# A change to a kernel

A Trainium2 kernel in raw Bass. Each change is traced through the code before it is run; then its result is given, and at the end why.

## The inputs

The reference program's inputs, by name, type and shape:

~~~text
x: float32 [4, 256, 256]
ctx_512: float32 [4, 256, 64]
g_xattn: float32 [2]
g_ffn: float32 [2]
L0_xattn_Wq: float32 [64, 64]
L0_xattn_Wk: float32 [64, 64]
L0_xattn_gamma_raw: float32 []
L0_ffn_gate_w: float32 [64, 256]
L0_ffn_w13: float32 [64, 256, 256]
L0_ffn_w2: float32 [64, 256, 128]
L1_xattn_Wq: float32 [256, 256]
L1_xattn_Wkv_expand: float32 [512, 64]
L1_xattn_Wout: float32 [256, 256]
L1_ffn_gate_w: float32 [8, 256]
L1_ffn_w_gate: float32 [8, 128, 256]
L1_ffn_w_up: float32 [8, 128, 256]
L1_ffn_w_down: float32 [8, 256, 128]
L1_ffn_sh_gate: float32 [256, 256]
L1_ffn_sh_up: float32 [256, 256]
L1_ffn_sh_down: float32 [256, 256]
L1_ffn_se_gate_w: float32 [1, 256]
~~~

## The kernel

This version passes the check below. Parts that the changes do not touch are left out, as marked.

~~~python
from contextlib import ExitStack
import concourse.bass as bass
from concourse import mybir
F32 = mybir.dt.float32
BF16 = mybir.dt.bfloat16
I32 = mybir.dt.int32
F32R = mybir.dt.float32r
ACT = mybir.ActivationFunctionType
ALU = mybir.AluOpType
AX = mybir.AxisListType
ds = bass.ds
P = 128
B, N, D = 4, 256, 256
DC = 64
T = B * N
TT = T // P
BT = N // P
KC = D // P
E0, TOP0 = 64, 8
I0 = 128
CAP = 192
SP_ = CAP // 2
SLOTS = E0 * CAP
# ... lines 24 to 29 left out
NH, HD = 16, 16
HP = 32
HG, GH = NH * HP // P, P // HP
HS = 64
UNITS = NH * HS // P
# ... lines 35 to 40 left out
LOWEST = -3.0e38
POW_AT = 2
SIM_SCALE = 1.0 / 16.0
HEAD_SCALE = HD ** -0.5
# ... lines 45 to 47 left out
    def done(self, ins):
        self.n += 1
        ins.then_inc(self.sem, 1)
    def wait(self, behind=0):
        self.eng.wait_ge(self.sem, self.n - behind)
# ... lines 53 to 56 left out
def gated_block(nc, xs, ys, x, ctxT, raw, wqk0, gate0, wexp, wq1, wk1, wv1, wo1, gate1, wgu1, wd1, spread, cf, cb, out):
    with ExitStack() as ctx:
        def sb(name, shape, dt=F32):
            return ctx.enter_context(nc.sbuf_tensor(name, shape, dt))
        def sem(name):
            return ctx.enter_context(nc.semaphore(name))
# ... lines 63 to 69 left out
        WO1 = sb("WO1", [P, KC, D])
        GATE1 = sb("GATE1", [P, KC, E1 + 1])
        with ExitStack() as early:
            WGU1 = early.enter_context(nc.sbuf_tensor("WGU1", [P, NF, KC, 2, P], F32))
        PP = sb("PP", [P, 2 * GH, N + P])
        XH = sb("XH", [P, KC, N], F32R)
        XL = sb("XL", [P, KC, N], F32R)
        XB3 = sb("XB3", [P, KC * N])
# ... lines 78 to 88 stand in the diff
        MOE = sb("MOE", [P, TT, D])
        K8 = sb("K8", [P, TT, TOP0])
        IDX = sb("IDX", [P, TT, TOP0], I32)
        W8 = sb("W8", [P, TT, TOP0])
        with ExitStack() as early:
            def sb_early(name, shape):
                return early.enter_context(nc.sbuf_tensor(name, shape, F32))
            XNT = sb_early("XNT", [P, KC, T])
# ... lines 97 to 99 left out
            C0M = sb_early("C0M", [P, TT, E0])
            C0X = sb_early("C0X", [P, TT, E0])
            WR = sb_early("WR", [P, RING, 3 * D])
            XE = sb_early("XE", [SP_, XRING, 2, D])
            XTE = sb_early("XTE", [P, 2, KC, CAP])
            SGE = sb_early("SGE", [P, 2, CAP])
            HE = sb_early("HE", [P, 2, CAP])
            OE = sb_early("OE", [SP_, 3, 2, D])
# ... lines 108 to 114 stand in the diff
        WGL = sb("WGL", [P, NF, KC, 2, P], F32R)
        QK = sb("QK", [P, 2, N])
        SIM = sb("SIM", [P, BT, N])
        TH = sb("TH", [P, BT, N])
        WORK = sb("WORK", [P, BT, N])
        TOP = sb("TOP", [P, BT, 8])
        AM = sb("AM", [P, BT, N])
        BASE = sb("BASE", [P, BT, N])
# ... lines 123 to 145 left out
        ODD = GB[:, 1, 0:6, :].rearrange("p (s k) n -> p s (k n)", s=3).rearrange("p s (t n) -> p s t n", t=BT)
        SIMS, THS, BASES = ((first[:, :, :], ODD[:, i, :, :]) for i, first in enumerate((SIM, TH, BASE)))
        CTB = sb("CTB", [DC, N])
        X2, X3, FA, OUT, SG1, H1, XR = BASE, SIM, TH, WORK, AM, XW, QK
        XN3 = EQ.rearrange("p j e -> p (j e)").rearrange("p (t d) -> p t d", t=BT)
        XF = X[:, :, :].rearrange("p t d -> p (t d)")
        OS = XF[:, 0:HG * N].rearrange("p (g n) -> p g n", g=HG)
        ONT = XF[:, HG * N:HG * N + BT * D].rearrange("p (t d) -> p t d", t=BT)
# ... lines 154 to 161 stand in the diff
        TP = sb("TP", [P, BT, 8])
        T8 = sb("T8", [P, BT, 8])
        EG = sb("EG", [P, BT, 16])
        ZP = sb("ZP", [P, 1])
        CM = sb("CM", [P, BT, E1 + 1])
        GS = sb("GS", [P, BT, 8])
        PS = ctx.enter_context(nc.psum_tensor("PS", [P, 8, 512], F32))
        def bank(i, **dims):
            shape = PS[:, i, :]
            return shape
        psQK = PS[:, 0, :].rearrange("p (a n) -> p a n", a=2)
        psS = PS[:, 1, :].rearrange("p (a n) -> p a n", a=2)
        psT = PS[:, 2, :].rearrange("p (a n) -> p a n", a=2)
        psX = PS[:, 3, :].rearrange("p (a n) -> p a n", a=2)
        psL = PS[:, 4, 0:BT * E0].rearrange("p (a n) -> p a n", a=BT)
        psR = PS[:, 5, 0:BT * E0].rearrange("p (a n) -> p a n", a=BT)
        psN = PS[:, 6, 0:E0]
        psXE = [PS[:, i, 0:KC * CAP].rearrange("p (k n) -> p k n", k=KC) for i in range(2)]
        psGE = [PS[:, 2 + i, 0:2 * CAP].rearrange("p (a n) -> p a n", a=2) for i in range(2)]
        psOE = [PS[0:SP_, 4 + i, :].rearrange("p (r n) -> p r n", r=2) for i in range(2)]
        psKc = PS[:, 3, :].rearrange("p (a n) -> p a n", a=2)
        psQc = PS[:, 4, :].rearrange("p (a n) -> p a n", a=2)
# ... lines 184 to 190 stand in the diff
        psNT = PS[:, 2, :].rearrange("p (a n) -> p a n", a=2)
        psY = psV = psX2 = psX3 = PS[:, 4, :].rearrange("p (a n) -> p a n", a=2)
        psG = PS[:, 4, 0:BT * (E1 + 1)].rearrange("p (a n) -> p a n", a=BT)
        psGU = PS[:, 5:7, :].rearrange("p s (a n) -> p s a n", a=2)
        psW = PS[:, 7, :].rearrange("p (a n) -> p a n", a=2)
        names = """loaded_ctx loaded_x loaded_raw loaded_gate0 loaded_l1 tanh_done scalars_done
            projected qk_copied scores_done sim_copied th_ready masked summed xn_ready xn_flipped
            xnt_copied logits_done max_ready exp_done dve_scalar dve_mix act_mix x1_kept
            stats_ready rs_ready coef_ready base_ready var_ready rsx_ready half_set eps_added
# ... lines 200 to 206 stand in the diff
        w_loaded = [sem(f"w_loaded{i}") for i in range(2)]
        wr_loaded = [sem(f"wr_loaded{i}") for i in range(RING)]
        xe_loaded = [sem(f"xe_loaded{i}") for i in range(XRING)]
        oe_stored = [sem(f"oe_stored{i}") for i in range(3)]
        gathered = [[sem(f"gathered{i}_{j}") for j in range(TOP0)] for i in range(BT)]
        def expert_steps(eng, step, first, last):
            for e in first:
                step(0, e)
            with eng.Fori(0, (E0 - 4) // RING) as turn:
# ... lines 216 to 225 left out
        def _(sp):
            sp.dma_start(RAW[:, :], raw.to_broadcast([P, 5])).then_inc(S["loaded_raw"], 16)
            sp.dma_start(CT[:, :], ctxT).then_inc(S["loaded_ctx"], 16)
            sp.dma_start(WQK0[:, :, :], wqk0).then_inc(S["loaded_ctx"], 16)
            sp.dma_start(X[:, :, :], x.rearrange("(t p) d -> p t d", p=P)).then_inc(S["loaded_x"], 16)
            sp.dma_start(CF[:, :], cf).then_inc(S["loaded_gate0"], 16)
            sp.dma_start(GATE0[:, :, :], gate0).then_inc(S["loaded_gate0"], 16)
            sp.dma_start(CB[:, :, :], cb).then_inc(S["loaded_gate0"], 16)
            sp.wait_ge(S["zero_set"], 1)
            for i in range(SLOTS // (8 * P)):
                sp.dma_start(xs[i * 8 * P:(i + 1) * 8 * P, :].rearrange("(p r) d -> p (r d)", p=P), ZERO)\
                  .then_inc(S["zeroed"], 16)
            for dst, src in ((WQ1[:, :, :, :], wq1), (WK1[:, :, :], wk1), (WV1[:, :], wv1), (WO1[:, :, :], wo1),
                             (GATE1[:, :, :], gate1), (SPREADB[:, :, :, :], spread), (WGU1[:, :, :, :, :], wgu1), (WD1[:, :, :], wd1)):
                sp.dma_start(dst, src).then_inc(S["loaded_l1"], 16)
            for i in range(RING):
                sp.dma_start(WR[:, i, :], wexp[i * P:(i + 1) * P, :]).then_inc(wr_loaded[i], 16)
            def load_slots(turn, place):
                e = turn * RING + place
                sp.dma_start(XE[:, place % XRING, :, :], xs[ds(e * CAP, CAP), :].rearrange("(p r) d -> p r d", r=2))\
                  .then_inc(xe_loaded[place % XRING], 16)
            sp.wait_ge(S["scattered"], 16 * TT * TOP0)
            for e in range(XRING):
                load_slots(0, e)
            def step(turn, place):
                e = turn * RING + place
                fixed = isinstance(turn, int)
                if not fixed or e - 1 + XRING < E0:
                    sp.wait_ge(S["xt_flipped"], e)
                    load_slots(turn, place - 1 + XRING)
                if not fixed or 0 <= e - 2 < E0 - RING:
                    sp.wait_ge(S["oe_done"], e - 1)
                    sp.dma_start(WR[:, (place - 2) % RING, :], wexp[ds((e + (RING - 2)) * P, P), :])\
# ... lines 259 to 261 left out
            with sp.Fori(0, 4) as turn:
# ... lines 263 to 266 left out
            for i in range(3):
                sp.wait_ge(oe_stored[i], 16 * len(range(i, E0, 3)))
            sp.sem_inc(S["all_stored"], 1)
            sp.wait_ge(S["flag_ready"], 1)
            with sp.If(sp.value_load(FLAG[0:1, 0:1])):
                sp.wait_ge(S["he_done"], E0)
                for s in range(2):
                    sp.dma_start(WE[:, s, :], wexp[s * P:(s + 1) * P, :]).then_inc(w_loaded[s], 16)
                with sp.Fori(1, E0 // 2) as i:
# ... lines 276 to 284 stand in the diff
            nc.gpsimd.memset(ZERO, 0.0).then_inc(S["zero_set"], 1)
            nc.gpsimd.memset(MINUS_HALF[:, :], -0.5).then_inc(S["half_set"], 1)
            pool.wait_ge(S["half_set"], 1)
            pool.wait_ge(S["stats_ready"], 1)
            nc.gpsimd.tensor_scalar(RSX[:, :, 3:4], MVX[:, :, 1:2], EPS, None, ALU.add).then_inc(S["eps_added"], 1)
            pool.wait_ge(S["eps_added"], 1)
            nc.gpsimd.tensor_tensor(RSX[:, :, 0:1], RSX[:, :, 3:4], MINUS_HALF[:, :].unsqueeze(2), ALU.pow).then_inc(S["rsx_ready"], 1)
            nc.gpsimd.memset(VA[:, :, :, :], 0.0).then_inc(S["pool_set"], 1)
            pool.wait_ge(S["pool_set"], 1)
            nc.gpsimd.memset(VA[:, :, :, HD:HD + 1], 1.0).then_inc(S["pool_set"], 1)
# ... lines 295 to 297 left out
            def norm_scale(b):
# ... lines 299 to 301 left out
                nc.gpsimd.tensor_tensor(RS[:, :, 0:1], RS[:, :, 3:4], MINUS_HALF[:, 0:BT].unsqueeze(2), ALU.pow).then_inc(S["rs_ready"], 1)
            norm_scale(0)
            pool.wait_ge(S["zeroed"], 16 * (SLOTS // (8 * P)))
            for t in range(TT):
                pool.wait_ge(S["xn_ready"], t // BT + 1)
                pool.wait_ge(S["idx_ready"], t // BT + 1)
                for j in range(TOP0):
                    if t % BT == BT - 1 and j == POW_AT and t // BT + 1 < B:
# ... lines 310 to 314 left out
            nc.gpsimd.tensor_copy(CTB[:, :], CT[:, 0:N]).then_inc(S["e_ctx"], 1)
# ... lines 316 to 322 left out
            for b in range(B):
# ... lines 324 to 327 left out
                if b:
                    pool.wait_ge(S["e_v"], b)
                    nc.gpsimd.tensor_copy(CTB[:, :], CT[:, b * N:(b + 1) * N]).then_inc(S["e_ctx"], 1)
        @block.tensor
        def _(pe):
            mm = nc.tensor.matmul
            pe.wait_ge(S["loaded_ctx"], 32)
            def scores(b):
                pe.wait_ge(S["qk_copied"], b)
                for a in range(2):
                    last = mm(psQK[:, a, :], WQK0[:, a, :], CT[:, b * N:(b + 1) * N], start=True, stop=True)
# ... lines 339 to 341 left out
                for t in range(BT):
                    last = mm(psS[:, t, :], QK[:, 0, t * P:(t + 1) * P], QK[:, 1, :], start=True, stop=True)
                last.then_inc(S["scores_done"], 1)
            def mix(b):
                pe.wait_ge(S["base_ready"], b + 1)
                pe.wait_ge(S["x1_kept"], b)
                for t in range(BT):
                    mm(psT[:, t, :], ident, BASES[b % 2][:, t, :], start=True, stop=False)
                    if t == 0:
                        pe.wait_ge(S["masked"], b + 1)
                    mm(psT[:, t, :], ident, AM[:, t, :], start=False, stop=False)
                    for c in range(BT):
                        last = mm(psT[:, t, c * P:(c + 1) * P], AM[:, c, t * P:(t + 1) * P], ident, start=False, stop=(c == BT - 1))
                last.then_inc(S["summed"], 1)
            def logits(b):
                pe.wait_ge(S["xn_ready"], b + 1)
                pe.wait_ge(S["xnt_copied"], b)
                for k in range(KC):
                    for t in range(BT):
                        last = nc.tensor.transpose(psX[:, k, t * P:(t + 1) * P], XNA[:, b * BT + t, k * P:(k + 1) * P], ident)
# ... lines 362 to 365 left out
                for t in range(BT):
                    for k in range(KC):
                        last = mm(psL[:, t, :], XNT[:, k, (b * BT + t) * P:(b * BT + t + 1) * P], GATE0[:, k, :], start=(k == 0), stop=(k == KC - 1))
                last.then_inc(S["logits_done"], 1)
            def ranks(b):
                pe.wait_ge(S["mask_ready"], b + 1)
                pe.wait_ge(S["idx_ready"], b)
                for t in range(BT):
                    n = b * BT + t
                    for m in range(n):
                        mm(psR[:, t, :], onesb, MB[:, m, :], start=(m == 0), stop=False)
                    last = mm(psR[:, t, :], before, MB[:, n, :], start=(n == 0), stop=True)
# ... lines 378 to 381 left out
            for b in range(B):
# ... lines 383 to 385 left out
                if b + 2 < B:
                    scores(b + 2)
            for n in range(TT):
                last = mm(psN, onesb, MB[:, n, :], start=(n == 0), stop=(n == TT - 1))
            last.then_inc(S["counted"], 1)
            def flip(turn, place):
# ... lines 392 to 395 left out
                for k in range(KC):
                    for r in range(2):
                        last = nc.tensor.transpose(psXE[place % 2][:, k, r * SP_:(r + 1) * SP_],
                                                   XE[:, place % XRING, r, k * P:(k + 1) * P], ident[0:SP_, 0:SP_])
                last.then_inc(S["xt_flipped"], 1)
            def gate_up(turn, place):
# ... lines 402 to 407 left out
                for a in range(2):
                    for k in range(KC):
                        last = mm(psGE[place % 2][:, a, :], W13[:, k, a, :], XTE[:, place % 2, k, :], start=(k == 0), stop=(k == KC - 1))
                last.then_inc(S["gue_done"], 1)
            def down_slots(turn, place):
# ... lines 413 to 416 left out
                for r in range(2):
                    last = mm(psOE[place % 2][:, r, :], HE[:, place % 2, r * SP_:(r + 1) * SP_], WR[:, place % RING, 2 * D:3 * D],
# ... lines 419 to 429 left out
            def all_tokens():
                with pe.Fori(0, E0 // 2) as i:
                    for s in range(2):
# ... lines 433 to 435 left out
                        for q in range(2):
                            pe.wait_ge(S["h_done"], (i * 2 + s) * 2 + q)
                            for a in range(2):
                                for k in range(KC):
                                    last = mm(PS[:, a, :], W13[:, k, a, :], XNT[:, k, q * 512:(q + 1) * 512],
# ... lines 441 to 443 left out
                            for t in range(4):
# ... lines 445 to 449 left out
                                mm(PS[:, 4 + t, 0:D], HH[:, q, t * P:(t + 1) * P], W2,
# ... lines 451 to 458 left out
            def spread(dst, part, which):
                for g in range(UNITS):
                    for i in range(2):
                        last = mm(dst[:, g, :], SPREAD[:, which + i, g % (UNITS // KC), :], part[:, i, g // (UNITS // KC), :],
                                  start=(i == 0), stop=(i == 1))
                return last
            def keys(b):
                pe.wait_ge(S["e_ctx"], b + 1)
                for m in range(KC):
                    last = mm(psKc[:, m, :], WK1[:, m, :], CTB[:, :], start=True, stop=True)
                last.then_inc(S["e_k"], 1)
            def spread_keys(b):
                pe.wait_ge(S["e_spread"], 1)
                pe.wait_ge(S["e_lo_k"], b + 1)
                spread(psK, KP, 0).then_inc(S["e_k_spread"], 1)
            def values(b):
                for t in range(BT):
                    last = mm(psV[:, t, :], CTB[:, t * P:(t + 1) * P], WV1[:, :], start=True, stop=True)
                last.then_inc(S["e_v"], 1)
            def down(f, c):
                pe.wait_ge(S["e_h"], f * NF + c + 1)
                pe.wait_ge(S["e_acc"], f * NF + c)
                for t in range(BT):
                    last = mm(psW[:, t, :], H1[:, c % 2, t * P:(t + 1) * P], WD1[:, c, :], start=True, stop=True)
                last.then_inc(S["e_down"], 1)
            def chunk(f, c):
                if c == 0:
                    pe.wait_ge(S["e_xl"], f + 1)
                if c >= 2:
                    pe.wait_ge(S["e_h"], f * NF + c - 1)
                for a in range(2):
                    for k in range(KC):
                        dst = psGU[:, c % 2, a, :]
                        mm(dst, WGH[:, c, k, a, :], XH[:, k, :], start=(k == 0), stop=False)
                        mm(dst, WGH[:, c, k, a, :], XL[:, k, :], start=False, stop=False)
                        last = mm(dst, WGL[:, c, k, a, :], XH[:, k, :], start=False, stop=(k == KC - 1))
# ... lines 495 to 500 stand in the diff
                        chunk(f, c)
                fill(0)
                pe.wait_ge(S["e_xn"], b + 1)
                pe.wait_ge(S["e_va"], b + 1)
                pe.wait_ge(S["e_gmax"], b)
                for k in range(KC):
                    for t in range(BT):
                        last = nc.tensor.transpose(psX2[:, k, t * P:(t + 1) * P], XN[:, t, k * P:(k + 1) * P], ident)
                last.then_inc(S["e_flip"], 1)
                fill(1)
                pe.wait_ge(S["e_xt"], b + 1)
                for m in range(KC):
                    for k in range(KC):
                        last = mm(psQc[:, m, :], WQ1[:, k, m, :], XB[:, k, :], start=(k == 0), stop=(k == KC - 1))
                last.then_inc(S["e_q"], 1)
                fill(2)
                pe.wait_ge(S["e_ks"], b + 1)
                pe.wait_ge(S["e_lo_q"], b + 1)
                spread(psQ, QP, 2).then_inc(S["e_q_spread"], 1)
                fill(3)
                pe.wait_ge(S["e_qs"], b * 4 + 4)
                for u in range(UNITS):
                    if u >= 2:
# ... lines 524 to 543 stand in the diff
                        for j in range(GH):
                            last = mm(psO[j * HP:(j + 1) * HP, g, c * P:N], VA[:, c, g * GH + j, :],
# ... lines 546 to 560 stand in the diff
                fill(8)
                pe.wait_ge(S["e_os"], b + 1)
                for t in range(BT):
                    for g in range(HG):
                        last = nc.tensor.transpose(PS[:, t, g * P:(g + 1) * P], OS[:, g, t * P:(t + 1) * P], ident)
                last.then_inc(S["e_ot"], 1)
                fill(9)
                pe.wait_ge(S["e_ont"], (b + 1) * BT)
                for k in range(KC):
                    for t in range(BT):
                        last = nc.tensor.transpose(psNT[:, k, t * P:(t + 1) * P], ONT[:, t, k * P:(k + 1) * P], ident)
# ... lines 572 to 575 left out
                for t in range(BT):
                    for k in range(KC):
                        last = mm(psY[:, t, :], ON[:, k, t * P:(t + 1) * P], WO1[:, k, :], start=(k == 0), stop=(k == KC - 1))
                last.then_inc(S["e_y"], 1)
                if ahead:
                    keys(b + 1)
                    pe.wait_ge(S["e_x3"], b + 1)
                    values(b + 1)
                    spread_keys(b + 1)
                    pe.wait_ge(S["e_va"], b + 2)
                pe.wait_ge(S["e_xn3"], b + 1)
                for k in range(KC):
                    for t in range(BT):
                        last = nc.tensor.transpose(psX3[:, k, t * P:(t + 1) * P], XN3[:, t, k * P:(k + 1) * P], ident)
                last.then_inc(S["e_flip3"], 1)
                pe.wait_ge(S["e_xt3"], b + 1)
                for t in range(BT):
                    for k in range(KC):
                        last = mm(psG[:, t, :], XB3[:, k * N + t * P:k * N + (t + 1) * P], GATE1[:, k, :], start=(k == 0), stop=(k == KC - 1))
# ... lines 595 to 598 left out
            pe.wait_ge(S["e_zeros"], 1)
            turn(0, None, True)
            pe.wait_ge(S["e_wl"], 2)
            with pe.Fori(0, B - 2) as f:
                turn(f + 1, f, True)
            turn(B - 1, B - 2, False)
            for c in range(NF):
                chunk(B - 1, c)
            down(B - 1, NF - 1)
        @block.scalar
        def _(act):
            A = nc.scalar
            act.wait_ge(S["loaded_raw"], 16)
            A.activation(SC[:, 0:1], RAW[:, 0:1], ACT.Tanh, scale=0.5).then_inc(S["tanh_done"], 1)
            A.activation(SC[:, 1:5], RAW[:, 1:5], ACT.Tanh).then_inc(S["tanh_done"], 1)
            def scores(b):
                act.wait_ge(S["projected"], b + 1)
                A.copy(QK[:, :, :], psQK).then_inc(S["qk_copied"], 1)
# ... lines 617 to 619 left out
                A.mul(SIMS[b % 2], psS, SIM_SCALE).then_inc(S["sim_copied"], 1)
                act.wait_ge(S["sim_copied"], b + 1)
                A.activation(THS[b % 2], SIMS[b % 2], ACT.Tanh, scale=0.5).then_inc(S["act_mix"], 1)
                act.wait_ge(S["act_mix"], b + 1)
                act.wait_ge(S["scalars_done"], 1)
                A.activation(THS[b % 2], THS[b % 2], ACT.Identity, scale=SC[:, 5:6], bias=SC[:, 5:6]).then_inc(S["th_ready"], 1)
            def base(b):
# ... lines 627 to 629 left out
                for t in range(BT):
                    n = b * BT + t
                    last = A.activation(BASES[b % 2][:, t, :], X[:, n, :], ACT.Identity, scale=RSX[:, n, 1:2], bias=RSX[:, n, 2:3])
# ... lines 633 to 637 left out
            for b in range(B):
                act.wait_ge(S["summed"], b + 1)
                A.copy(X1[:, b * BT:(b + 1) * BT, :], psT).then_inc(S["x1_kept"], 1)
                act.wait_ge(S["xn_flipped"], b + 1)
                A.copy(XNT[:, :, b * N:(b + 1) * N], psX).then_inc(S["xnt_copied"], 1)
                act.wait_ge(S["mask_ready"], b + 1)
                for t in range(BT):
                    n = b * BT + t
                    last = A.activation(C0[:, n, :], psL[:, t, :], ACT.Exp, bias=SM[:, n, 0:1], accum_out=SM[:, n, 1:2])
                last.then_inc(S["exp_done"], 1)
                if b + 2 < B:
                    scores(b + 2)
                    base(b + 2)
            A.preload_act_table(ACT.Silu)
            def copy_flipped(turn, place):
# ... lines 653 to 656 left out
                A.copy(XTE[:, place % 2, :, :], psXE[place % 2]).then_inc(S["xt_copied"], 1)
            def step(turn, place):
# ... lines 659 to 664 left out
                A.activation(SGE[:, place % 2, :], psGE[place % 2][:, 0, :], ACT.Silu).then_inc(S["silue_done"], 1)
                if place >= 2:
                    store_slots(turn, place - 2)
            def store_slots(turn, place):
                e = turn * RING + place
                act.wait_ge(S["oe_copied"], e + 1)
                act.dma_start(ys[ds(e * CAP, CAP), :].rearrange("(p r) d -> p r d", r=2), OE[:, place % 3, :, :])\
# ... lines 672 to 676 left out
            def all_tokens():
                with act.Fori(0, E0) as e:
                    for q in range(2):
# ... lines 680 to 682 left out
                        A.activation(SG[:, q, :], PS[:, 0, :], ACT.Silu).then_inc(S["silu_done"], 1)
# ... lines 684 to 686 left out
            act.wait_ge(S["loaded_l1"], 16 * 8)
            act.wait_ge(S["all_stored"], 1)
            act.wait_ge(S["general_done"], 1)
            A.copy(SPREAD[:, :, :, :], SPREADB[:, :, :, :]).then_inc(S["e_spread"], 1)
            def keys_values(b):
                act.wait_ge(S["e_k"], b + 1)
                A.copy(KP[:, 0, :, :], psKc).then_inc(S["e_hi_k"], 1)
                act.wait_ge(S["e_v"], b + 1)
# ... lines 695 to 706 stand in the diff
                        chunk(f, c)
                fill(0)
                act.wait_ge(S["e_flip"], b + 1)
                A.copy(XB[:, :, :], psX2).then_inc(S["e_xt"], 1)
                A.copy(XR[:, :, :], X2[:, :, :]).then_inc(S["e_xr"], 1)
                fill(1)
                act.wait_ge(S["e_q"], b + 1)
                A.copy(QP[:, 0, :, :], psQc).then_inc(S["e_hi_q"], 1)
                fill(2)
                act.wait_ge(S["e_q_spread"], b + 1)
# ... lines 717 to 726 stand in the diff
                for h in range(NH):
                    act.wait_ge(S["e_s2"], b * NH + h + 1)
                    if h >= 2 * GH:
                        act.wait_ge(S["e_av"], b * HG + h // GH - 1)
                    A.activation(PP[:, h % (2 * GH), :], ps2[:, h % 3, 0:N + P], ACT.Exp, scale=HEAD_SCALE).then_inc(S["e_exp"], 1)
                act.wait_ge(S["e_av"], (b + 1) * HG)
                A.copy(OS[:, :, :], psO).then_inc(S["e_os"], 1)
                fill(8)
                fill(9)
                act.wait_ge(S["e_nt"], b + 1)
                A.copy(ON[:, :, :], psNT).then_inc(S["e_on"], 1)
# ... lines 738 to 741 left out
                A.copy(XB3[:, :], PS[:, 4, :]).then_inc(S["e_xt3"], 1)
                act.wait_ge(S["e_xt3"], b + 1)
                A.copy(XH.rearrange("p k n -> p (k n)"), XB3[:, :]).then_inc(S["e_xh"], 1)
                act.wait_ge(S["e_gmax"], b + 1)
                for t in range(BT):
                    A.activation(EG[:, t, 0:E1], G14[:, t, 0:E1], ACT.Exp, bias=GS[:, t, 0:1])
                A.activation(EG[:, :, E1:E1 + 1], GS[:, :, 2:3], ACT.Exp, scale=-1.0)
                for t in range(BT):
                    last = A.activation(EG[:, t, E1 + 1:E1 + 2], TP[:, t, 1:2], ACT.Exp, bias=GS[:, t, 0:1])
# ... lines 751 to 757 stand in the diff
            turn(0, None, True)
            with act.Fori(0, B - 2) as f:
                turn(f + 1, f, True)
            turn(B - 1, B - 2, False)
            for c in range(NF):
                chunk(B - 1, c)
        @block.vector
        def _(dve):
# ... lines 766 to 777 left out
            def norm_stats(st, src, ST, MV, RS):
                tiles = ST.shape[1]
                for t in range(tiles):
                    st.done(V.bn_stats(ST[:, t, :], src(t)))
# ... lines 782 to 797 left out
            def norm(st, src, dst):
                norm_stats(st, lambda t: src[:, t, :], ST, MV, RS)
                for t in range(BT):
                    last = V.tensor_scalar(dst[:, t, :], src[:, t, :], MV[:, t, 0:1], RS[:, t, 0:1], ALU.subtract, ALU.mult)
                return last
            st = Steps(dve, S["dve_mix"])
            def top_rounds(b, first, last):
                for r in range(first, last):
                    src = SIMS[b % 2] if r == 0 else WORK
                    for t in range(BT):
                        if r:
                            st.wait(1)
                        st.done(V.max(TOP[:, t, :], src[:, t, :]))
                    if r < ROUNDS - 1:
                        for t in range(BT):
                            st.wait(1)
                            st.done(V.match_replace(WORK[:, t, :], TOP[:, t, :], src[:, t, :], LOWEST))
# ... lines 815 to 853 left out
            def mix_norm(b):
                dve.wait_ge(S["var_ready"], b + 1)
                dve.wait_ge(S["rs_ready"], b + 1)
                for t in range(BT):
                    last = V.tensor_scalar(XNA[:, b * BT + t, :], X1[:, b * BT + t, :], MV[:, t, 0:1], RS[:, t, 0:1], ALU.subtract, ALU.mult)
# ... lines 859 to 871 left out
            def place(b):
# ... lines 873 to 875 left out
                st.done(V.tensor_scalar(OV[:, :, :], psR, float(CAP), None, ALU.is_ge))
                st.done(V.tensor_tensor(keys, psR, slot_base, ALU.add))
# ... lines 878 to 892 left out
            for b in range(B):
                mask(b)
                ahead = b + 1 < B
# ... lines 896 to 915 left out
            V.tensor_scalar(FLAG[:, :], FM[:, :], float(CAP), None, ALU.is_gt).then_inc(S["flag_ready"], 1)
            dve.wait_ge(S["exp_done"], B)
# ... lines 918 to 920 left out
            st.done(V.tensor_tensor(C0[:, :, :], C0[:, :, :], SM[:, :, 2:3].to_broadcast([P, TT, E0]), ALU.mult))
# ... lines 922 to 924 left out
            st.done(V.tensor_tensor(C0M[:, :, :], C0[:, :, :], C0X[:, :, :], ALU.subtract))
            for t in range(TT):
                st.wait()
                st.done(V.tensor_tensor(EQ[:, :, :], KEY[:, t:t + 1, :].to_broadcast([P, TOP0, E0]),
                                        K8[:, t, :].unsqueeze(2).to_broadcast([P, TOP0, E0]), ALU.is_equal))
                st.wait()
                st.done(V.tensor_tensor(EQ[:, :, :], EQ[:, :, :], C0M[:, t:t + 1, :].to_broadcast([P, TOP0, E0]), ALU.mult))
# ... lines 932 to 950 left out
            def all_tokens():
                dve.wait_ge(S["pool_set"], 5)
                with dve.Fori(0, E0) as e:
                    for q in range(2):
# ... lines 955 to 957 left out
                        V.tensor_tensor(HH[:, q, :], SG[:, q, :], PS[:, 1, :], ALU.mult).then_inc(S["h_done"], 1)
                        for t in range(4):
                            n = q * 4 + t
                            dve.wait_ge(S["o_done"], e * TT + n + 1)
                            V.scalar_tensor_tensor(MOE[:, n, :], PS[:, 4 + t, 0:D], C0X[:, n, ds(e, 1)], MOE[:, n, :],
                                                   ALU.mult, ALU.add).then_inc(S["o_used"], 1)
                dve.wait_ge(S["o_used"], E0 * TT)
            with dve.If(dve.value_load(FLAG[0:1, 0:1])):
                all_tokens()
            dve.sem_inc(S["general_done"], 1)
# ... lines 968 to 975 stand in the diff
            def low_weights(first):
                part = slice(first, first + NF // 2)
                dve.wait_ge(S["e_wh"], 1)
                V.tensor_tensor(WGL[:, part, :, :, :].rearrange("p c k a n -> p (c k a n)"), WGU1[:, part, :, :, :].rearrange("p c k a n -> p (c k a n)"),
                                WGH[:, part, :, :, :].rearrange("p c k a n -> p (c k a n)").bitcast(F32), ALU.subtract).then_inc(S["e_wl"], 1)
            def combine(st, b, t):
                for j in range(TOP0):
                    dve.wait_ge(gathered[t][j], (b + 1) * 16)
# ... lines 984 to 991 left out
            def enter(st, b):
# ... lines 993 to 995 left out
                norm(st, X2, XN).then_inc(S["e_xn"], 1)
            def split_keys(b):
                dve.wait_ge(S["e_hi_k"], b + 1)
                V.tensor_tensor(KP[:, 1, :, :], psKc, KP[:, 0, :, :].bitcast(F32), ALU.subtract).then_inc(S["e_lo_k"], 1)
# ... lines 1000 to 1033 left out
            def weights(st, b):
# ... lines 1035 to 1037 left out
                st.done(V.tensor_tensor(G14R[:, :, 0:E1], G14[:, :, 0:E1], G14R[:, :, 0:E1], ALU.not_equal))
                dve.wait_ge(S["e_gexp"], b + 1)
                st.done(V.tensor_scalar(EG[:, :, E1:E1 + 2], EG[:, :, E1:E1 + 2], 1.0, None, ALU.add))
                st.wait()
                st.done(V.reciprocal(EG[:, :, E1 + 2:E1 + 4], EG[:, :, E1:E1 + 2]))
                st.wait()
                st.done(V.tensor_copy(CM[:, :, E1:E1 + 1], EG[:, :, E1 + 2:E1 + 3]))
                for t in range(BT):
# ... lines 1046 to 1051 stand in the diff
                        chunk(f, c)
                fill(0)
                if f is not None:
                    weights(st, f)
                fill(1)
                if f is None:
                    low_weights(0)
                dve.wait_ge(S["e_hi_q"], b + 1)
                V.tensor_tensor(QP[:, 1, :, :], psQc, QP[:, 0, :, :].bitcast(F32), ALU.subtract).then_inc(S["e_lo_q"], 1)
                fill(2)
                if f is None:
                    low_weights(NF // 2)
                    dve.wait_ge(S["e_zeros"], 1)
                dve.wait_ge(S["e_q_spread"], b + 1)
                for j in range(2):
                    r, g = slice(j * HS, (j + 1) * HS), slice(UNITS // 2, UNITS)
                    V.tensor_copy(QS[r, g, j, :], psQ[r, g, :]).then_inc(S["e_qs"], 1)
                fill(3)
                for u in range(UNITS):
                    dve.wait_ge(S["e_s1"], b * UNITS + u + 1)
                    for t in range(BT):
                        last = V.tensor_reduce(NM[:, t, u * 2:(u + 1) * 2], ps1[:, u % 2, :, t * P:t * P + (t + 1) * P],
                                               AX.X, ALU.max, negate=True)
# ... lines 1075 to 1084 stand in the diff
                    dve.wait_ge(S["e_xr"], b + 1)
                    for t in range(BT):
                        combine(st, b + 1, t)
                    enter(st, b + 1)
                fill(8)
                dve.wait_ge(S["e_ot"], b + 1)
                st.done(V.reciprocal(RD[:, :, :], psOT[:, :, :, HD]))
                st.wait()
                for t in range(BT):
                    V.tensor_tensor(ONT[:, t, :].rearrange("p (h c) -> p h c", h=NH), psOT[:, t, :, 0:HD],
                                    RD[:, t, :].unsqueeze(2).to_broadcast([P, NH, HD]), ALU.mult).then_inc(S["e_ont"], 1)
                fill(9)
# ... lines 1097 to 1100 left out
                V.scalar_tensor_tensor(X3[:, :, :], psY, c_att1, XR[:, :, :], ALU.mult, ALU.add).then_inc(S["e_x3"], 1)
                if ahead:
                    split_keys(b + 1)
                dve.wait_ge(S["e_x3"], b + 1)
                norm(st, X3, XN3).then_inc(S["e_xn3"], 1)
                dve.wait_ge(S["e_xh"], b + 1)
                V.tensor_tensor(XL.rearrange("p k n -> p (k n)"), XB3[:, :], XH.rearrange("p k n -> p (k n)").bitcast(F32),
                                ALU.subtract).then_inc(S["e_xl"], 1)
# ... lines 1109 to 1115 left out
            with dve.Fori(0, B - 2) as f:
                turn(st, f + 1, f, True)
                st.end()
            turn(st, B - 1, B - 2, False)
            chunk(B - 1, 0)
            weights(st, B - 1)
            for c in range(1, NF):
                chunk(B - 1, c)
            leave(B - 1)
            st.end()
def kernel(**inputs):
    import ml_dtypes
    import numpy as np
    import concourse.bacc as bacc
    from concourse.bass_utils import run_bass_kernel_spmd
    def at(name):
        return np.asarray(inputs[name])
    def chunks(w):
        return w.reshape(-1, P, w.shape[-1]).transpose(1, 0, 2)
    w13, w2 = at("L0_ffn_w13"), at("L0_ffn_w2")
    w13T = w13.transpose(0, 2, 1).reshape(E0, KC, P, 2 * I0).transpose(0, 2, 1, 3).reshape(E0, P, KC * 2 * I0)
    wexp = np.concatenate([w13T, w2.transpose(0, 2, 1)], axis=2).reshape(E0 * P, 3 * D)
    wkv = at("L1_xattn_Wkv_expand").T
    gate = np.concatenate([at("L1_ffn_w_gate"), at("L1_ffn_sh_gate").reshape(2, P, D)])
    up = np.concatenate([at("L1_ffn_w_up"), at("L1_ffn_sh_up").reshape(2, P, D)])
    gu = np.stack([gate, up], axis=1)
    wgu = gu.reshape(NF, 2, P, KC, P).transpose(4, 0, 3, 1, 2)
# ... lines 1143 to 1152 stand in the diff
            for j in range(2):
# ... lines 1154 to 1165 stand in the diff
        "raw": raw,
        "wqk0": np.pad(np.stack([at("L0_xattn_Wq").T, at("L0_xattn_Wk").T], axis=1), ((0, 0), (0, 0), (0, P - DC))),
        "gate0": chunks(at("L0_ffn_gate_w").T),
        "wexp": wexp,
        "wq1": chunks(at("L1_xattn_Wq").T).reshape(P, KC, KC, P),
        "wk1": wkv[:, :D].reshape(DC, KC, P),
        "wv1": wkv[:, D:],
        "wo1": chunks(at("L1_xattn_Wout").T),
        "gate1": chunks(np.concatenate([at("L1_ffn_gate_w"), at("L1_ffn_se_gate_w")]).T),
# ... lines 1175 to 1177 left out
        "cf": cf,
        "cb": cb,
# ... lines 1180 to 1182 left out
    for name, a in ins.items():
        a = np.ascontiguousarray(a)
# ... lines 1185 to 1191 left out
    return r.results[0]["out_0"].reshape(B, N, D)
~~~

## The check

Each version is built for the chip and then run in the instruction-level simulator with its race detector on. The run must end, and the outputs must be finite and agree with the reference within bounds. A version can fail by a data race, a semaphore race, a deadlock, NaN or inf, wrong values, a read of memory that it has not written, or a refusal by the build. The simulator fills memory that was never written with NaN and refuses most reads of bytes that still belong to an earlier tile.

## Change 1, to the kernel above

~~~diff
--- before.py
+++ after.py
@@ -78,11 +78,12 @@
         PAST = sb("PAST", [P, NF * KC * 2 * P - 2 * GH * (N + P) - 3 * KC * N])
         WD1 = sb("WD1", [P, NF, D])
         SPREADB = sb("SPREADB", [P, 4, UNITS // KC, P], BF16)
-        CF = sb("CF", [P, P + NH + BT * E0])
-        ident, sel_head = CF[:, 0:P], CF[:, P:P + NH]
-        slot_base = CF[:, P + NH:].rearrange("p (t e) -> p t e", t=BT)
-        CB = sb("CB", [P, 5, P], BF16)
-        identb, mask_qk, mask_kq, before, onesb = (CB[:, i, :] for i in range(5))
+        CF = sb("CF", [P, P + 1 + BT * E0])
+        ident, one_rows = CF[:, 0:P], CF[:, P:P + 1]
+        slot_base = CF[:, P + 1:].rearrange("p (t e) -> p t e", t=BT)
+        CB = sb("CB", [P, 7, P], BF16)
+        identb, before, onesb = (CB[:, i, :] for i in range(3))
+        masks_qk, masks_kq = CB[:, 3:5, :], CB[:, 5:7, :]
         RAW = sb("RAW", [P, 5])
         SC = sb("SC", [P, 8])
         X1 = sb("X1", [P, TT, D])
@@ -108,7 +109,6 @@
         KP = sb("KP", [P, 2, KC, N], F32R)
         QP = sb("QP", [P, 2, KC, N], F32R)
         SPREAD = sb("SPREAD", [P, 4, UNITS // KC, P], F32R)
-        SEL = sb("SEL", [P, NH, P], F32R)
         KS = sb("KS", [P, UNITS, N], F32R)
         QS = sb("QS", [P, UNITS, 2, N], F32R)
         WGH = sb("WGH", [P, NF, KC, 2, P], F32R)
@@ -154,8 +154,8 @@
         ON = XF[:, HG * N + BT * D:].rearrange("p (k n) -> p k n", k=KC)
         VA = sb("VA", [P, BT, NH, HP])
         NM = sb("NM", [P, BT, NH])
-        NMP = sb("NMP", [P, BT, 2, NH], F32R)
-        MT = sb("MT", [P, N], F32R)
+        NMP = sb("NMP", [P, 2, BT, 2, 2, UNITS // 2], F32R)
+        MT = sb("MT", [NH, 2, N], F32R)
         RD = sb("RD", [P, BT, NH])
         G14 = sb("G14", [P, BT, 16])
         G14R = sb("G14R", [P, BT, 16])
@@ -184,7 +184,7 @@
         psK = PS[:, 0:4, :].rearrange("p b (g n) -> p (b g) n", g=2)
         psQ = psK
         ps1 = PS[:, 0:4, :].rearrange("p (s h) c -> p s h c", s=2)
-        psM = PS[0:2 * NH, 0, 0:N]
+        psM = PS[0:NH, 4, :].rearrange("p (i n) -> p i n", i=2)
         ps2 = PS[:, 0:3, :]
         psO = PS[:, 3:5, :].rearrange("p b (g n) -> p (b g) n", g=2)
         psOT = PS[:, 0:2, :].rearrange("p t (h c) -> p t h c", h=NH)
@@ -200,7 +200,7 @@
             gu_done silu_done h_done o_done o_used
             zero_set zeroed mask_ready ranked idx_ready scattered counted flag_ready w8_ready
             all_stored general_done gb_used xt_flipped xt_copied gue_done silue_done he_done oe_done oe_copied dve_w8
-            e_ctx e_spread e_wh e_wl e_zeros e_xh e_xl e_va e_xr e_x3 e_xn e_flip e_xt e_k e_v e_q e_hi_k e_hi_q e_lo_k e_lo_q e_k_spread e_q_spread e_ks e_qs e_s1 e_max e_nm e_flipmax e_mt
+            e_ctx e_spread e_wh e_wl e_zeros e_xh e_xl e_va e_xr e_x3 e_xn e_flip e_xt e_k e_v e_q e_hi_k e_hi_q e_lo_k e_lo_q e_k_spread e_q_spread e_ks e_qs e_s1 e_max e_nm e_flipmax e_mt e_rows0 e_rows1
             e_set e_s2 e_exp e_av e_os e_ot e_ont e_nt e_on e_y e_xn3 e_flip3 e_xt3 e_gate e_gmax e_gexp
             e_gu e_silu e_h e_down e_acc e_out dve_l1 pool_set stored""".split()
         S = {n: sem(n) for n in names}
@@ -276,9 +276,22 @@
                     for s in range(2):
                         sp.wait_ge(S["o_done"], (i * 2 + s - 1) * TT)
                         sp.dma_start(WE[:, s, :], wexp[ds(i * (2 * P) + s * P, P), :]).then_inc(w_loaded[s], 16)
-            with sp.Fori(0, B) as b:
+            def maxima_rows(b):
+                for i in range(2):
+                    sp.wait_ge(S["e_mt"], b * 2 + i + 1)
+                    us = slice(i * UNITS // 2, (i + 1) * UNITS // 2)
+                    for j in range(2):
+                        for a in range(2):
+                            row, src = j * HS + 3 * HD + a, (a * 2 + j) * (UNITS // 2)
+                            sp.dma_start(QS[row:row + 1, us, j, :].bitcast(F32), MT[src:src + UNITS // 2, i, :].bitcast(F32)).then_inc(S[f"e_rows{i}"], 16)
+            def store(b):
                 sp.wait_ge(S["e_out"], b + 1)
                 sp.dma_start(out[ds(b * N, N), :].rearrange("(t p) d -> p t d", p=P), OUT[:, :, :]).then_inc(S["stored"], 16)
+            maxima_rows(0)
+            with sp.Fori(0, B - 1) as f:
+                maxima_rows(f + 1)
+                store(f)
+            store(B - 1)
             sp.wait_ge(S["stored"], 16 * B)
         @block.gpsimd
         def _(pool):
@@ -495,6 +508,15 @@
                 last.then_inc(S["e_gu"], 1)
                 if c:
                     down(f, c - 1)
+            def diagonal(dst):
+                return dst.rearrange("p (i n) -> p i n", n=P)[:, 0:3:2, :]
+            def flip_maxima(b, i):
+                pe.wait_ge(S["e_nm"], b * 2 + i + 1)
+                pe.wait_ge(S["e_mt"], b * 2 + i)
+                for t in range(BT):
+                    last = nc.tensor.transpose(psM[:, i, t * P:(t + 1) * P],
+                                               NMP[:, i, t, :, :, :].rearrange("p a j u -> p (a j u)").bitcast(F32), ident)
+                last.then_inc(S["e_flipmax"], 1)
             def turn(b, f, ahead):
                 def fill(c):
                     if f is not None:
@@ -524,20 +546,18 @@
                         pe.wait_ge(S["e_max"], b * UNITS + u - 1)
                     for j in range(2):
                         for t in range(BT):
-                            dst = ps1[:, u % 2, j, t * P:t * P + (t + 1) * P]
-                            mm(dst, QS[:, u, j, t * P:(t + 1) * P], KS[:, u, 0:(t + 1) * P], start=True, stop=False)
-                            last = mm(dst[:, t * P:(t + 1) * P], identb, mask_qk, start=False, stop=True)
+                            mm(ps1[:, u % 2, j, t * P:t * P + (t + 1) * P], QS[:, u, j, t * P:(t + 1) * P], KS[:, u, 0:(t + 1) * P],
+                               start=(t == 0), stop=False)
+                    for j in range(2):
+                        last = mm(diagonal(ps1[:, u % 2, j, :]), identb, masks_qk, start=False, stop=True)
                     last.then_inc(S["e_s1"], 1)
                     if u in (2, 5):
                         fill(4 + u // 3)
+                    if u == 5:
+                        flip_maxima(b, 0)
                 fill(6)
-                pe.wait_ge(S["e_nm"], b + 1)
-                for t in range(BT):
-                    last = nc.tensor.transpose(psM[:, t * P:(t + 1) * P],
-                                               NMP[:, t, :, :].rearrange("p a h -> p (a h)").bitcast(F32), ident)
-                last.then_inc(S["e_flipmax"], 1)
+                flip_maxima(b, 1)
                 fill(7)
-                pe.wait_ge(S["e_mt"], b + 1)
                 def average(g):
                     pe.wait_ge(S["e_exp"], b * NH + (g + 1) * GH)
                     for c in range(BT):
@@ -546,15 +566,14 @@
                                       PP[:, g % 2 * GH + j, c * N:N + c * P], start=(c == 0), stop=(c == BT - 1))
                     last.then_inc(S["e_av"], 1)
                 for h in range(NH):
+                    if h % (NH // 2) == 0:
+                        pe.wait_ge(S[f"e_rows{h // (NH // 2)}"], (b + 1) * 64)
                     if h >= 3:
                         pe.wait_ge(S["e_exp"], b * NH + h - 2)
                     dst, u, j = ps2[:, h % 3, :], h // 2, h % 2
                     mm(dst[:, 0:N], KS[:, u, 0:P], QS[:, u, j, :], start=True, stop=False)
-                    mm(dst[:, 0:N], SEL[:, h, :], MT[:, :], start=False, stop=False)
-                    mm(dst[:, 0:P], identb, mask_kq, start=False, stop=True)
-                    mm(dst[:, N:N + P], KS[:, u, P:N], QS[:, u, j, P:N], start=True, stop=False)
-                    mm(dst[:, N:N + P], SEL[:, h, :], MT[:, P:N], start=False, stop=False)
-                    mm(dst[:, N:N + P], identb, mask_kq, start=False, stop=True).then_inc(S["e_s2"], 1)
+                    mm(dst[:, N:N + P], KS[:, u, P:N], QS[:, u, j, P:N], start=False, stop=False)
+                    mm(diagonal(dst), identb, masks_kq, start=False, stop=True).then_inc(S["e_s2"], 1)
                     if h >= GH and h % GH == 1:
                         average(h // GH - 1)
                 average(HG - 1)
@@ -695,12 +714,15 @@
                 A.copy(VA[:, :, :, 0:HD], psV.rearrange("p t (h c) -> p t h c", h=NH)).then_inc(S["e_va"], 1)
             def spread_keys(b):
                 act.wait_ge(S["e_k_spread"], b + 1)
-                A.copy(KS[:, :, :], psK).then_inc(S["e_ks"], 1)
+                A.activation(KS[:, :, :], psK, ACT.Identity, bias=one_rows).then_inc(S["e_ks"], 1)
             def chunk(f, c):
                 act.wait_ge(S["e_gu"], f * NF + c + 1)
                 if c >= 2:
                     act.wait_ge(S["e_h"], f * NF + c - 1)
                 A.activation(SG1[:, c % 2, :], psGU[:, c % 2, 0, :], ACT.Silu).then_inc(S["e_silu"], 1)
+            def copy_maxima(b, i):
+                act.wait_ge(S["e_flipmax"], b * 2 + i + 1)
+                A.copy(MT[:, i, :], psM[:, i, :]).then_inc(S["e_mt"], 1)
             def turn(b, f, ahead):
                 def fill(c):
                     if f is not None:
@@ -717,10 +739,11 @@
                 for j in range(2):
                     r, g = slice(j * HS, (j + 1) * HS), slice(0, UNITS // 2)
                     A.copy(QS[r, g, j, :], psQ[r, g, :]).then_inc(S["e_qs"], 1)
-                for c in range(3, 7):
+                for c in range(3, 6):
                     fill(c)
-                act.wait_ge(S["e_flipmax"], b + 1)
-                A.copy(MT[0:2 * NH, :], psM).then_inc(S["e_mt"], 1)
+                copy_maxima(b, 0)
+                fill(6)
+                copy_maxima(b, 1)
                 fill(7)
                 if f is None:
                     act.wait_ge(S["e_wl"], 2)
@@ -751,7 +774,6 @@
                 last.then_inc(S["e_gexp"], 1)
             keys_values(0)
             act.wait_ge(S["e_set"], 1)
-            A.copy(SEL[:, :, :], sel_head.unsqueeze(2).to_broadcast([P, NH, P]))
             spread_keys(0)
             A.copy(QS.rearrange("p g j n -> p (g j n)"), ZP[:, 0:1].to_broadcast([P, UNITS * 2 * N])).then_inc(S["e_zeros"], 1)
             A.copy(WGH[:, :, :, :, :], WGU1[:, :, :, :, :]).then_inc(S["e_wh"], 1)
@@ -968,8 +990,6 @@
             dve.wait_ge(S["pool_set"], 5)
             st = Steps(dve, S["dve_l1"])
             st.done(V.memset(ZP[:, :], 0.0))
-            st.wait()
-            st.done(V.tensor_copy(MT[:, :], ZP[:, 0:1].to_broadcast([P, N])))
             st.end()
             dve.sem_inc(S["e_set"], 1)
             dve.wait_ge(S["all_stored"], 1)
@@ -1046,6 +1066,15 @@
                     st.done(V.scalar_tensor_tensor(CM[:, t, 0:E1], EG[:, t, 0:E1], EG[:, t, E1 + 3:E1 + 4], G14R[:, t, 0:E1],
                                                    ALU.mult, ALU.mult))
                 st.wait()
+            def split_maxima(st, b, i):
+                dve.wait_ge(S["e_max"], b * UNITS + (i + 1) * (UNITS // 2))
+                heads = NM[:, :, i * (NH // 2):(i + 1) * (NH // 2)].rearrange("p t (u j) -> p t j u", j=2)
+                for t in range(BT):
+                    st.done(V.tensor_copy(NMP[:, i, t, 0, :, :], heads[:, t, :, :]))
+                st.wait()
+                for t in range(BT):
+                    last = V.tensor_tensor(NMP[:, i, t, 1, :, :], heads[:, t, :, :], NMP[:, i, t, 0, :, :].bitcast(F32), ALU.subtract)
+                last.then_inc(S["e_nm"], 1)
             def turn(st, b, f, ahead):
                 def fill(c):
                     if f is not None:
@@ -1075,10 +1104,9 @@
                     last.then_inc(S["e_max"], 1)
                     if u in (2, 5):
                         fill(4 + u // 3)
-                dve.wait_ge(S["e_max"], (b + 1) * UNITS)
-                st.done(V.tensor_copy(NMP[:, :, 0, :], NM[:, :, :]))
-                st.wait()
-                V.tensor_tensor(NMP[:, :, 1, :], NM[:, :, :], NMP[:, :, 0, :].bitcast(F32), ALU.subtract).then_inc(S["e_nm"], 1)
+                    if u == 4:
+                        split_maxima(st, b, 0)
+                split_maxima(st, b, 1)
                 fill(6)
                 fill(7)
                 if ahead:
@@ -1143,10 +1171,10 @@
     down = np.concatenate([at("L1_ffn_w_down").transpose(0, 2, 1), at("L1_ffn_sh_down").T.reshape(2, P, D)])
     raw = np.concatenate([at("L0_xattn_gamma_raw").reshape(1), at("g_xattn"), at("g_ffn")])[None, :]
     row, col = np.arange(P)[:, None], np.arange(P)[None, :]
-    cf = np.zeros((P, P + NH + BT * E0), np.float32)
+    cf = np.zeros((P, P + 1 + BT * E0), np.float32)
     cf[:, 0:P] = np.eye(P)
-    cf[:, P:P + NH] = (row == col[:, :NH]) | (row == NH + col[:, :NH])
-    cf[:, P + NH:] = np.tile(np.arange(E0) * CAP + 1, BT)
+    cf[:, P:P + 1] = (row % HS == 3 * HD) | (row % HS == 3 * HD + 1)
+    cf[:, P + 1:] = np.tile(np.arange(E0) * CAP + 1, BT)
     spread = np.zeros((P, 4, UNITS // KC, P), ml_dtypes.bfloat16)
     for i, rows in enumerate(((0, 2), (1,), (0, 1), (2,))):
         for g in range(UNITS // KC):
@@ -1154,12 +1182,13 @@
                 for r in rows:
                     for d in range(HD):
                         spread[(g * 2 + j) * HD + d, i, g, j * HS + r * HD + d] = 1.0
-    cb = np.zeros((P, 5, P), ml_dtypes.bfloat16)
+    cb = np.zeros((P, 7, P), ml_dtypes.bfloat16)
     cb[:, 0] = np.eye(P)
-    cb[:, 1] = np.where(col > row, -1.0e38, 0.0)
-    cb[:, 2] = np.where(row > col, -1.0e38, 0.0)
-    cb[:, 3] = row < col
-    cb[:, 4] = 1.0
+    cb[:, 1] = row < col
+    cb[:, 2] = 1.0
+    for i in range(2):
+        cb[:, 3 + i] = np.where(col > row, -1.0e38, 0.0)
+        cb[:, 5 + i] = np.where(row > col, -1.0e38, 0.0)
     ins = {
         "x": at("x").reshape(T, D),
         "ctxT": at("ctx_512").reshape(T, DC).T,
~~~

### Trace

1. Hunks in order.
 - CF shrinks to P+1+BT*E0. `one_rows` replaces `sel_head`. CB goes from 5 to 7 planes, with `masks_qk` and `masks_kq` two planes each.
 - SEL is dropped. NMP becomes [P,2,BT,2,2,4] and MT becomes [16,2,256].
 - psM moves from bank 0 to bank 4, partitions 0-15.
 - Semaphores e_rows0 and e_rows1 are added. SP gains `maxima_rows` and a peeled loop.
 - PE gains `diagonal` and `flip_maxima`. First-score and second-score matmuls use fewer start flags, and the SEL matmuls go.
 - ACT uses a bias in `spread_keys`, and `copy_maxima` twice. The SEL copy goes.
 - DVE drops the MT zeroing and gains `split_maxima`.
 - The host arrays change.

2. Sizes. UNITS = 16*64/128 = 8, so UNITS//2 = 4. NMP holds 64 floats as before. MT grows by 1 KiB and CB by 512 B, while SEL gives back 16*128*4 = 8 KiB. Space shrinks.

3. Do the constants agree? Host planes are 0 identity, 1 `row < col`, 2 ones, 3-4 qk and 5-6 kq. The kernel takes `identb, before, onesb` as 0-2, then 3:5 and 5:7. CF column P is 1 where row%64 is 48 or 49, and slot_base starts at P+1 on both sides. They match.

4. Key rows. `spread` fills rows j*64+r*16+d for r = 0..2, so rows 48-63 of each half come out of psK as zero. `bias=one_rows` adds 1 to rows 48, 49, 112 and 113 and 0 elsewhere. The Trainium skill's ScalarE page gives func(scale*in+bias) with a [128,1] bias pointer, reading PSUM and writing SBUF. ACT already read CF for the removed SEL copy at nearly the same place, after `all_stored`, which can only follow PE transposes using ident. CF is therefore loaded.

5. Do the ones disturb the first scores? QS[r,g,j,:] is copied from psQ over all 64 rows each turn, so rows 48 and 49 are reset to zero. The other half's rows stay zero from e_zeros. The product adds 0 until the DMAs land.

6. Row mapping. NM column 2u+j is written at unit u. `heads` for i holds 8 columns viewed as j,u. Flattened "a j u" gives index a*8+j*4+u, and the source is (a*2+j)*4: for a=1, j=1 it is 12..15. The destination is row j*64+48+a, units i*4..i*4+3, slot j. For h=11, u=5 and j=1: i=1, source rows 5 (hi) and 13 (lo), destination rows 112 and 113. The second score reads `QS[:, u, j, :]` against key ones, adding hi+lo of the query's negated maximum. This equals the removed SEL product.

7. Does a maxima DMA overwrite QS while PE reads it? Half 0 writes units 0-3. `flip_maxima(b, 0)` follows unit 5 on PE, e_flipmax leads to e_mt on ACT, and SP waits b*2+1. Matmuls complete in order, so the reads of units 0-3 are finished; units 6 and 7 are disjoint bytes. Half 1 follows unit 7. Next turn's QS copies wait e_q_spread, issued by PE after it waited both e_rows.

8. Counts for e_rows. Each half issues 4 DMAs of 16, 64 per turn. PE waits (b+1)*64 at h=0 and h=8: 64, 128, 192, 256. Only the full total is taken, as the DMA page demands. The next increments need e_mt of the next turn, after PE passed this wait. MT is rewritten only after that as well.

9. Bank 4. Before psM it holds psX2 and psQc. ACT and DVE read psQc before e_hi_q and e_lo_q; DVE's split is later in its program than e_lo_q, and PE waited e_lo_q itself. Is i=1 written while ACT copies i=0? `pe.wait_ge(S["e_mt"], b * 2 + i)` gives b*2+1, so that copy is finished. psO reaches bank 4 at g=2, called at h=13, after e_rows1, hence after the second copy. Bank 4 collision closes.

10. Banks 0-3 lost the old e_mt wait before the second scores. Unit 6 uses banks 0-1 and unit 7 banks 2-3. `flip_maxima(b,1)` waits e_nm = b*2+2, set after DVE waited e_max for all 8 units. So h=0 on bank 0 is safe.

11. Written-bits. In ps1, t=0 starts and clears the whole bank; t=1 writes columns 128-383 with clear bits and overwrites. `diagonal` picks blocks 0 and 2, columns 0-127 and 256-383: the t=0 diagonal and 128+128. It accumulates there. In ps2 the start covers 0-255, the second matmul overwrites 256-383 with clear bits, and the mask hits the same blocks. The PSUM page states this idiom for disjoint columns. No other group uses those banks between.

12. DVE order: unit 4, then split 0 with e_max ≥ 8b+4, then units 5-7 and split 1. Units 5-7 write NM columns 10-15, disjoint from heads 0-7. `st.wait()` stands between the copies and the subtraction. At i=1 the e_max wait is 8b+8. Last turn: 32. e_nm waits 1,2,...,8 match two increments per turn.

13. Deadlock? PE does fill(5), flip 0, units 6-7, fill(6), flip 1, fill(7). ACT does fill 3-5, copy 0, fill 6, copy 1, fill 7. DVE splits 0 before fill(5), needing only e_s1 up to unit 4, which PE gives before its fill(5). PE's fill(6) calls down(5), needing DVE chunk 5, run before unit 6. ACT's chunk 6 waits e_h for chunk 4. No cycle.

14. SP order: rows 0, rows 1, store 0, rows 2, store 1, rows 3, store 2, store 3. Rows 2 stands behind e_out ≥ 1, produced by block 0's output in turn 1 (`leave` is largely unseen, but its block's fills all lie in turn f+1). An OUT reuse wait for block 1 needs store 0, already reachable after rows 1. Closed as far as printed.

15. Removed MT zeroing: MT now has 16 partitions, each half wholly written by `A.copy(MT[:, i, :], psM[:, i, :])` from two 128-column transposes. No unwritten byte is read. ZP and e_set remain.

16. Operand legality. Transpose input [128,16] gives [16,128] fp32 in PSUM. The row DMAs bitcast both sides to F32, so no cast is asked of HWDGE, and values are already rounded. The destination is [1,4,256] against a source of [4,256]: 1024 elements each, dim 0 carrying the partition on both sides. Whether the builder wants equal ranks, or objects to F32 writes beneath F32R reads, the Trainium skill does not say.

17. Weighing: no ordering, count or value fault is found. The riskiest new access is the DMA into QS rows 48/49 and 112/113, closed before use by `pe.wait_ge(S[f"e_rows{h // (NH // 2)}"], (b + 1) * 64)` and before overwriting by e_mt. The residual risk is a build refusal of that DMA's shape or dtype view. The forecast is a pass.

Verdict before the run: it passes the check (chance of passing: 82 in 100).

### Result

The version passed the check. It also gave the right result on a Trainium2 chip.

## Why change 1 passed

A near version failed with a data race:

~~~text
PsumBankConflict: PSUM bank conflict (core 0): PE WRITE(PS) and the earlier Activation READ(PS) both use PSUM bank 4, partitions 0-31, and nothing orders them: the earlier instruction is Activation instruction #246 and engine PE is only synchronized with Activation instructions through #245.
Prior Instruction I-3252 : ACT TensorCopy wait:S[e_flipmax]>=1 out=[dt.float32r@MT_set:[[512, 16], [1, 256]]] in=[dt.float32@PS_set+2048:[[4096, 16], [1, 256]]]  update:S[e_mt]++1
[cut]
~~~

From that version to this one:

~~~diff
--- before.py
+++ after.py
@@ -201,5 +201,5 @@
             zero_set zeroed mask_ready ranked idx_ready scattered counted flag_ready w8_ready
             all_stored general_done gb_used xt_flipped xt_copied gue_done silue_done he_done oe_done oe_copied dve_w8
-            e_ctx e_spread e_wh e_wl e_zeros e_xh e_xl e_va e_xr e_x3 e_xn e_flip e_xt e_k e_v e_q e_hi_k e_hi_q e_lo_k e_lo_q e_k_spread e_q_spread e_ks e_qs e_s1 e_max e_nm e_flipmax e_mt e_rows
+            e_ctx e_spread e_wh e_wl e_zeros e_xh e_xl e_va e_xr e_x3 e_xn e_flip e_xt e_k e_v e_q e_hi_k e_hi_q e_lo_k e_lo_q e_k_spread e_q_spread e_ks e_qs e_s1 e_max e_nm e_flipmax e_mt e_rows0 e_rows1
             e_set e_s2 e_exp e_av e_os e_ot e_ont e_nt e_on e_y e_xn3 e_flip3 e_xt3 e_gate e_gmax e_gexp
             e_gu e_silu e_h e_down e_acc e_out dve_l1 pool_set stored""".split()
@@ -284,5 +284,5 @@
                         for a in range(2):
                             row, src = j * HS + 3 * HD + a, (a * 2 + j) * (UNITS // 2)
-                            sp.dma_start(QS[row:row + 1, us, j, :].bitcast(F32), MT[src:src + UNITS // 2, i, :].bitcast(F32)).then_inc(S["e_rows"], 16)
+                            sp.dma_start(QS[row:row + 1, us, j, :].bitcast(F32), MT[src:src + UNITS // 2, i, :].bitcast(F32)).then_inc(S[f"e_rows{i}"], 16)
             def store(b):
                 sp.wait_ge(S["e_out"], b + 1)
@@ -513,4 +513,5 @@
             def flip_maxima(b, i):
                 pe.wait_ge(S["e_nm"], b * 2 + i + 1)
+                pe.wait_ge(S["e_mt"], b * 2 + i)
                 for t in range(BT):
                     last = nc.tensor.transpose(psM[:, i, t * P:(t + 1) * P],
@@ -567,5 +568,5 @@
                 for h in range(NH):
                     if h % (NH // 2) == 0:
-                        pe.wait_ge(S["e_rows"], b * 128 + (h // (NH // 2) + 1) * 64)
+                        pe.wait_ge(S[f"e_rows{h // (NH // 2)}"], (b + 1) * 64)
                     if h >= 3:
                         pe.wait_ge(S["e_exp"], b * NH + h - 2)
~~~

The two halves of `psM` occupy different columns of one bank: `psM = PS[0:NH, 4, :]`. PE fills half 1 while ACT may still be reading half 0 through `A.copy(MT[:, i, :], psM[:, i, :])`.

The Trainium skill's PSUM page gives the rule. Two engines must not access one bank and 32-partition quadrant at once, even at disjoint columns. The message states the same rule for "PSUM bank 4, partitions 0-31".

The line that keeps it right is `pe.wait_ge(S["e_mt"], b * 2 + i)` in `flip_maxima`. At b=0, i=1 it asks for 1, which only the completed half-0 copy gives. At b=1, i=0 it asks for 2.

The near version lacks that line. Its message names a PE write and ACT instruction #246, I-3252, which waits `S[e_flipmax]>=1`, reads bank 4 and increments `e_mt`. PE was synchronized only through #245. The message does not print the PE instruction; likely it is the half-1 transpose. Its `e_nm` wait orders DVE's work, not the ACT copy.

Later use of bank 4 is covered too. `average(2)` is called at h=13, after the `e_rows1` wait at h=8, and those DMAs follow the half-1 copy. The near version was not run on a chip as far as printed. This version gave the right result there.

The trace in hindsight. Step 9 decided it: it asks whether half 1 is written during the half-0 copy and closes that with the `e_mt` wait, the line the near version lacks. Recounted: 64 per half and turn, up to 256; `e_max` up to 32; `e_nm` 1 to 8; source rows 5 and 13 for h=11. Step 14 rested partly on the left-out `leave`; the passing run settles that no deadlock arose there. Step 16 left open the [1,4,256] against [4,256] DMA and its F32 views; the build accepted them and the chip result was right.

To carry over. When a PSUM transfer is split into halves that share a bank, check that the writer of the second half waits for the other engine's read of the first, even though their columns are disjoint.
